# A change to a kernel

A Trainium2 kernel in raw Bass. Each change is traced through the code before it is run; then its result is given, and at the end why.

## The inputs

From the reference program:

~~~python
kernel_name = 'mk_flamingo_gated_d2_seqx_r4_9b6004'
~~~

The reference program's inputs, by name, type and shape:

~~~text
x: float32 [8, 256, 512]
ctx_2048: float32 [8, 256, 512]
g_xattn: float32 [2]
g_ffn: float32 [2]
L0_xattn_q_w: float32 [512, 512]
L0_xattn_q_b: float32 [512]
L0_xattn_k_w: float32 [512, 512]
L0_xattn_k_b: float32 [512]
L0_xattn_v_w: float32 [512, 512]
L0_xattn_v_b: float32 [512]
L0_xattn_k_img_w: float32 [512, 512]
L0_xattn_k_img_b: float32 [512]
L0_xattn_v_img_w: float32 [512, 512]
L0_xattn_v_img_b: float32 [512]
L0_xattn_o_w: float32 [512, 512]
L0_xattn_o_b: float32 [512]
L0_xattn_norm_q_w: float32 [512]
L0_xattn_norm_k_w: float32 [512]
L0_xattn_norm_k_img_w: float32 [512]
L0_ffn_w_gate: float32 [2048, 512]
L0_ffn_w_up: float32 [2048, 512]
L0_ffn_w_down: float32 [512, 2048]
L0_ffn_ln_weight: float32 [2048]
L1_xattn_Wq: float32 [512, 2048]
L1_xattn_Wk: float32 [512, 2048]
L1_xattn_Wv: float32 [512, 2048]
L1_xattn_Wo: float32 [2048, 512]
L1_ffn_ln1_w: float32 [512]
L1_ffn_ln2_w: float32 [512]
L1_ffn_kv_d_w: float32 [512, 128]
L1_ffn_q_d_w: float32 [512, 128]
L1_ffn_k_u_w: float32 [128, 256]
L1_ffn_v_u_w: float32 [128, 512]
L1_ffn_q_u_w: float32 [128, 256]
L1_ffn_rope_k_w: float32 [512, 256]
L1_ffn_rope_q_w: float32 [128, 256]
L1_ffn_o_w: float32 [512, 512]
L1_ffn_sh_gate: float32 [512, 256]
L1_ffn_sh_up: float32 [512, 256]
L1_ffn_sh_down: float32 [256, 512]
L1_ffn_r_gate: float32 [7, 512, 256]
L1_ffn_r_up: float32 [7, 512, 256]
L1_ffn_r_down: float32 [7, 256, 512]
L1_ffn_router_w: float32 [512, 7]
L1_ffn_router_b: float32 [7]
~~~

## The kernel

This version passes the check below. Parts that the changes do not touch are left out, as marked.

~~~python
from contextlib import ExitStack
import numpy as np
import concourse.bass as bass
from concourse import mybir
ALU = mybir.AluOpType
ACT = mybir.ActivationFunctionType
AX = mybir.AxisListType
F32 = mybir.dt.float32
F32R = mybir.dt.float32r
BF16 = mybir.dt.bfloat16
I32 = mybir.dt.int32
U32 = mybir.dt.uint32
P = 128
BATCH, SEQ, D = 8, 256, 512
TOK = BATCH * SEQ
TILES = TOK // P
TB = SEQ // P
C = D // P
# ... lines 19 to 21 left out
RMS_EPS = 1e-6
def f32(ap):
    return ap.bitcast(F32)
# ... lines 25 to 35 left out
        self.eng, self.sem, self.begun, self.base, self.n = eng, sem, begun, 0, 0
    def turn(self, base):
        self.base, self.n = base, 0
    def step(self, ins):
        ins.then_inc(self.sem, 1)
        self.n += 1
# ... lines 42 to 53 left out
class Norm:
    def __init__(self, nc, tag, x, begun, place):
# ... lines 56 to 59 left out
        self.stats_done, self.steps = nc.alloc_semaphore(f"{tag}_ln_stats_done"), nc.alloc_semaphore(f"{tag}_ln_steps")
# ... lines 61 to 78 left out
def chunks(bank):
    return bank.rearrange("p (c q) -> p c q", c=C)
class Attention:
    def __init__(self, nc, ctx, tag, begun, ident, units, scale, turned_buffers, causal=False):
# ... lines 83 to 85 left out
        def sb(name, shape, dt=F32):
            return ctx.enter_context(nc.sbuf_tensor(f"{tag}_{name}", shape, dt))
        self.prob = sb("prob", [P, 2, 4, SEQ])
        self.prob_t = sb("prob_t", [P, turned_buffers, TB, 4, SEQ])
        self.peak, self.neg_peak, self.mass, self.inv_mass = (sb(n, [P, 2, 4]) for n in ("peak", "neg_peak", "mass", "inv_mass"))
        self.s_ps = ctx.enter_context(nc.psum_tensor(f"{tag}_s_ps", [P, 4, SEQ], F32))
        self.t_ps = ctx.enter_context(nc.psum_tensor(f"{tag}_t_ps", [P, TB, 512], F32))
        self.o_ps = ctx.enter_context(nc.psum_tensor(f"{tag}_o_ps", [P, 2, 512], F32))
        def sem(name):
            return nc.alloc_semaphore(f"{tag}_{name}")
# ... lines 96 to 98 left out
        self.o_ready, self.o_hi_done, self.o_lo_done = sem("o_ready"), sem("o_hi_done"), sem("o_lo_done")
    def keys(self, u):
        return P if self.causal and u % 2 == 0 else SEQ
    def key_tiles(self, u):
        return self.keys(u) // P
    def scores(self, pe, b, u, q_of, k_of, mask=None, ident_b=None):
# ... lines 105 to 114 left out
    def find_peak(self, dve, b, u, scale=None):
# ... lines 116 to 127 left out
    def exponentials(self, act, b, u, scale=None):
# ... lines 129 to 168 left out
        buf = (par * self.groups + g) % self.buffers
        to = self.prob_t[:, buf, t, :, (u % TB) * P:(u % TB + 1) * P]
        of = self.t_ps[:, t, :].rearrange("p (j q) -> p j q", j=4)
# ... lines 172 to 180 left out
        buf = (par * self.groups + g) % self.buffers
# ... lines 182 to 184 left out
    def output_high(self, act, b, g, to, of):
        act.wait_ge(self.o_ready, b * self.groups + g + 1)
        act.activation(to, of, ACT.Copy).then_inc(self.o_hi_done, 1)
    def output_low(self, dve, b, g, to, high, of):
        dve.wait_ge(self.o_hi_done, b * self.groups + g + 1)
        dve.tensor_tensor(to, of, f32(high), ALU.subtract).then_inc(self.o_lo_done, 1)
def image_attention(nc, x_res, ident, begun, x_in, ctx_t, w_t, rows, gate):
    tag = "a"
    HD = D // NH
    SCALE = float(HD) ** -0.5
    QB, KB, VB, OB, NQ, NK = range(6)
    WQ, WK, WV, WO = range(4)
    CHAIN = 1 + 9
    with ExitStack() as ctx:
        def sb(name, shape, dt=F32):
            return ctx.enter_context(nc.sbuf_tensor(f"{tag}_{name}", shape, dt))
        def sem(name):
            return nc.alloc_semaphore(f"{tag}_{name}")
        w_hi = [sb(f"w_hi{n}", [P, C, D], F32R) for n in range(4)]
        w_lo = [sb(f"w_lo{n}", [P, C, D], F32R) for n in range(4)]
        row = sb("row", [P, 6, D])
        gate_sb, gain = sb("gate_sb", [P, 1]), sb("gain", [P, 1])
        ctx_f = sb("ctx_f", [P, C, SEQ])
        ctx_hi, ctx_lo = sb("ctx_hi", [P, C, SEQ], F32R), sb("ctx_lo", [P, C, SEQ], F32R)
        xt_hi, xt_lo = sb("xt_hi", [P, C, SEQ], F32R), sb("xt_lo", [P, C, SEQ], F32R)
        xn, qf, kf = sb("xn", [P, TB, D]), sb("qf", [P, TB, D]), sb("kf", [P, TB, D])
        qt_hi, qt_lo = sb("qt_hi", [P, C, SEQ], F32R), sb("qt_lo", [P, C, SEQ], F32R)
        kt_hi, kt_lo = sb("kt_hi", [P, C, SEQ], F32R), sb("kt_lo", [P, C, SEQ], F32R)
        v = sb("v", [P, 2, TB, D])
        prob = sb("prob", [P, 2, 4, TB, SEQ])
# ... lines 215 to 256 stand in the diff
        def free_of(name, s):
            return ring_free[use_of[name, s] % 2]
        def await_ready(eng, name, s):
            eng.wait_ge(ring_ready, use_of[name, s] + 1)
        def await_free(eng, name, s):
            eng.wait_ge(free_of(name, s), use_of[name, s] // 2 + 1)
        @block.sync
        def _(sp):
# ... lines 265 to 278 stand in the diff
                sp.dma_start(ctx_f[:, :, :], ctx_t[s]).then_inc(ctx_in, 16)
        @block.gpsimd
        def _(pool):
            def context_low(s):
                pool.wait_ge(ctx_hi_done, s + 1)
                if s > 0:
                    await_ready(pool, "v1", s - 1)
                pool.tensor_tensor(ctx_lo[:, :, :], ctx_f[:, :, :], f32(ctx_hi[:, :, :]), ALU.subtract).then_inc(ctx_lo_done, 1)
            def add_row(s):
                pool.wait_ge(xn_done, TB * s + TB)
                for t in range(TB):
                    ins = pool.tensor_tensor(x_res[:, s * TB + t, :], x_res[:, s * TB + t, :], row[:, OB, :], ALU.add)
                ins.then_inc(row_added, 1)
# ... lines 292 to 328 stand in the diff
                n = use_of[name, s]
                if n >= 2:
                    pe.wait_ge(ring_free[n % 2], n // 2)
                emit(ring[:, n % 2, :]).then_inc(ring_ready, 1)
            def turned(of):
                def emit(bank):
                    for c in range(C):
                        mm = pe.transpose(bank[:, c * P:(c + 1) * P], of[:, c * P:(c + 1) * P], ident[:, :])
                    return mm
                return emit
            def projected(hi, lo, n, t):
                def emit(bank):
# ... lines 341 to 345 left out
            def keys(s, t):
                if t == 0:
                    pe.wait_ge(ctx_lo_done, s + 1)
                use(f"k{t}", s, projected(ctx_hi, ctx_lo, WK, t))
            def values(s, t):
                use(f"v{t}", s, projected(ctx_hi, ctx_lo, WV, t))
            def queries(s, t):
                if t == 0:
# ... lines 354 to 371 stand in the diff
                        mm = pe.transpose(bank[:, t * P:(t + 1) * P], neg_peak[:, t, :], ident[:, :])
                    return mm
                pe.wait_ge(peak_done, C * i + C)
                use("mt", i, emit)
            def scores(s, c):
                if c == 0:
# ... lines 378 to 383 left out
                for t in range(TB):
                    tok = slice(t * P, (t + 1) * P)
                    for n, (q, k) in enumerate(((qt_hi, kt_lo), (qt_hi, kt_hi), (qt_lo, kt_hi))):
                        for j in range(4):
                            mine = slice(HD * j, HD * (j + 1))
                            mm = pe.matmul(s_ps[:, j, t, :], q[mine, c, tok], k[mine, c, :], start=n == 0, stop=n == 2)
# ... lines 390 to 395 stand in the diff
                for t in range(TB):
                    tok = slice(t * P, (t + 1) * P)
                    for n, (k, q) in enumerate(((kt_lo, qt_hi), (kt_hi, qt_hi), (kt_hi, qt_lo))):
                        for j in range(4):
                            mine = slice(HD * j, HD * (j + 1))
                            pe.matmul(s_ps[:, j, t, :], k[mine, c, tok], q[mine, c, :], start=n == 0, stop=False)
                    for j in range(4):
                        mine = slice(HD * j, HD * (j + 1))
                        mm = pe.matmul(s_ps[:, j, t, :], pick[mine, c, :], peak_t[mine, :], start=False, stop=True)
                mm.then_inc(st_ready, 1)
            def weigh(i, c):
                n = C * i + c
# ... lines 408 to 452 stand in the diff
                    weigh(i, 1)
                    masses(i, 0)
                if nxt:
                    queries(i + 1, 1)
# ... lines 457 to 498 stand in the diff
                    await_ready(act, "v1", s - 1)
                act.activation(ctx_hi[:, :, :], ctx_f[:, :, :], ACT.Copy).then_inc(ctx_hi_done, 1)
            def peaks(i):
                await_ready(act, "mt", i)
# ... lines 503 to 522 stand in the diff
                    act.wait_ge(k_squared, TB * s + 1)
                if s > 0:
                    act.wait_ge(q_squared, TB * s)
                act.activation(junk[:, :], kf[:, t, :], ACT.Square, accum_out=k_sum[:, t:t + 1]).then_inc(k_squared, 1)
            def square_query(s, t):
                await_free(act, f"q{t}", s)
# ... lines 529 to 531 left out
                act.activation(junk[:, :], qf[:, t, :], ACT.Square, accum_out=q_sum[:, t:t + 1]).then_inc(q_squared, 1)
            def exponentials(i, c):
                n = C * i + c
                act.wait_ge(st_ready, n + 1)
                if n >= 2:
                    act.wait_ge(w_ready, n - 1)
                    act.wait_ge(fold_done, n - 1)
# ... lines 539 to 599 stand in the diff
                    dve.bn_stats(stats[:, t, :], x_res[:, s * TB + t, :]).then_inc(stats_done, 1)
                dve.wait_ge(stats_done, TB * s + TB)
                for t in range(TB):
                    ins = dve.bn_aggr(agg[:, t, :], stats[:, t, :])
                return ins
            def normalise(s):
                if s > 0:
                    await_ready(dve, "xt1", s - 1)
                for t in range(TB):
                    dve.tensor_scalar(xn[:, t, :], x_res[:, s * TB + t, :], agg[:, t, 0:1], kx_rstd[:, TB + t:TB + t + 1],
                                      ALU.subtract, ALU.mult).then_inc(xn_done, 1)
            def key_scales(s):
                kx_chain.turn((CHAIN + 2) * (s + 1))
                if here(s + 1):
                    kx_chain.step(spread(s + 1))
                    kx_chain.wait()
# ... lines 616 to 622 stand in the diff
                kx_chain.wait()
                inverse_sqrt(dve, kx_chain, kx_rstd[:, :], kx_var[:, :], kx_tmp[:, :])
                kx_chain.wait()
            def scale_keys(s):
                for t in range(TB):
                    dve.scalar_tensor_tensor(kf[:, t, :], kf[:, t, :], kx_rstd[:, t:t + 1], row[:, NQ, :], ALU.mult,
                                             ALU.mult).then_inc(k_hat_done, 1)
# ... lines 630 to 636 stand in the diff
            def scale_queries(s):
                for t in range(TB):
                    dve.tensor_scalar(qf[:, t, :], qf[:, t, :], q_rstd[:, t:t + 1], SCALE, ALU.mult, ALU.mult).then_inc(q_hat_done, 1)
            def biased(name, s, to, n):
                await_ready(dve, name, s)
                dve.tensor_tensor(to, bank_of(name, s), row[:, n, :], ALU.add).then_inc(free_of(name, s), 1)
# ... lines 643 to 646 left out
            def value(s, t):
                biased(f"v{t}", s, v[:, s % 2, t, :], VB)
            def low(name, s, t, to, high, done):
                dve.wait_ge(done, TB * s + t + 1)
                cols = slice(t * P, (t + 1) * P)
                dve.tensor_tensor(to[:, :, cols], chunks(bank_of(f"{name}{t}", s)), f32(high[:, :, cols]),
                                  ALU.subtract).then_inc(free_of(f"{name}{t}", s), 1)
            def find_peak(s, c):
                dve.wait_ge(s_ready, C * s + c + 1)
                if s > 0:
# ... lines 657 to 740 stand in the diff
    NB = F // 512
    WEIGHTS = D * F
    with ExitStack() as ctx:
        def sb(name, shape, dt=F32):
            return ctx.enter_context(nc.sbuf_tensor(f"b_{name}", shape, dt))
        def sem(name):
            return nc.alloc_semaphore(f"b_{name}")
        wq = [sb(f"wq{n}", [P, WEIGHTS // P], BF16) for n in range(3)]
        w_mean = sb("w_mean", [P, 3])
        gate_sb, gain = sb("gate_sb", [P, 1]), sb("gain", [P, 1])
# ... lines 751 to 753 left out
        with ExitStack() as prep:
            raw = [prep.enter_context(nc.sbuf_tensor(f"b_raw{n}", [P, WEIGHTS // P], F32)) for n in range(3)]
            ones = prep.enter_context(nc.sbuf_tensor("b_ones", [P, P], F32))
            part, scale = (prep.enter_context(nc.sbuf_tensor(f"b_{n}", [P, 3], F32)) for n in ("part", "scale"))
            total = prep.enter_context(nc.psum_tensor("b_total", [P, 512], F32))
            w_in = [sem(f"w_in{n}") for n in range(3)]
            small_in, summed, ones_done, total_ready, scaled, spread, rounded = (
# ... lines 761 to 806 left out
        xn = sb("xn", [P, TB, D])
# ... lines 808 to 824 left out
        d_ps = ctx.enter_context(nc.psum_tensor("b_d_ps", [P, 512], F32))
        steps, xn_done, spread_x, xq_done, xt_ready, xqt_done = (sem(n) for n in ("steps", "xn_done", "spread_x", "xq_done", "xt_ready", "xqt_done"))
# ... lines 827 to 1012 left out
            def add_to_x(n, par):
                dve.wait_ge(d_ready, n + 1)
                dve.wait_ge(down_done, n + 1)
                x = tile_of(x_res, n)
                dve.scalar_tensor_tensor(x, d_ps[:, :], down_scale[:, par:par + 1], x, ALU.mult, ALU.add).then_inc(x_done, 1)
# ... lines 1018 to 1042 left out
    HD = 2048 // NH
# ... lines 1044 to 1047 left out
        def sb(name, shape, dt=F32):
            return ctx.enter_context(nc.sbuf_tensor(f"cn_{name}", shape, dt))
        def sem(name):
            return nc.alloc_semaphore(f"cn_{name}")
        xn, xt = sb("xn", [P, 2, TB, D]), sb("xt", [P, 2, C, SEQ])
        norm_of = Norm(nc, "cn", x_res, begun, ctx.enter_context)
        bank = ctx.enter_context(nc.psum_tensor("cn_bank", [P, 2, TB, 512], F32))
        xn_done, turned, copied, stored = sem("xn_done"), sem("turned"), sem("copied"), [sem("stored0"), sem("stored1")]
# ... lines 1056 to 1105 left out
        def sb(name, shape, dt=F32):
            return ctx.enter_context(nc.sbuf_tensor(f"c_{name}", shape, dt))
        def sem(name):
            return nc.alloc_semaphore(f"c_{name}")
        w_hi = [sb(f"w_hi{n}", [P, C, D], F32R) for n in range(4)]
        w_lo = [sb(f"w_lo{n}", [P, C, D], F32R) for n in range(4)]
        raw = sb("raw", [P, 2, C, D])
        gate_sb, gain = sb("gate_sb", [P, 1]), sb("gain", [P, 1])
        xt_f, ctx_f = sb("xt_f", [P, C, SEQ]), sb("ctx_f", [P, C, SEQ])
        xt_hi, xt_lo = sb("xt_hi", [P, C, SEQ], F32R), sb("xt_lo", [P, C, SEQ], F32R)
        ctx_hi, ctx_lo = sb("ctx_hi", [P, C, SEQ], F32R), sb("ctx_lo", [P, C, SEQ], F32R)
        qt, kt = sb("qt", [P, 2, 4, SEQ]), sb("kt", [P, 2, 4, SEQ])
        v = sb("v", [P, 2, TB, 4 * HD])
        o_hi, o_lo = sb("o_hi", [P, 4, SEQ], F32R), sb("o_lo", [P, 4, SEQ], F32R)
        att = Attention(nc, ctx, "c", begun, ident, TB, SCALE, 1)
        ring = ctx.enter_context(nc.psum_tensor("c_ring", [P, 2, 512], F32))
        gate_in, w_in, w_hi_done, w_lo_done, gain_done = sem("gate_in"), [sem("w_in0"), sem("w_in1")], sem("w_hi_done"), sem("w_lo_done"), sem("gain_done")
        xt_in, ctx_in, xt_hi_done, xt_lo_done = sem("xt_in"), sem("ctx_in"), sem("xt_hi_done"), sem("xt_lo_done")
        ctx_hi_done, ctx_lo_done, ring_ready, ring_free = sem("ctx_hi_done"), sem("ctx_lo_done"), sem("ring_ready"), sem("ring_free")
# ... lines 1125 to 1181 left out
            def context_low(n):
                pool.wait_ge(ctx_hi_done, n + 1)
                pool.tensor_tensor(ctx_lo[:, :, :], ctx_f[:, :, :], f32(ctx_hi[:, :, :]), ALU.subtract).then_inc(ctx_lo_done, 1)
# ... lines 1185 to 1199 left out
            def use(k0, k, emit, first=False, count=1):
                pe.wait_ge(ring_free, k0 if first else k0 + (k - 1))
                emit(ring[:, k % 2, :]).then_inc(ring_ready, count)
# ... lines 1203 to 1271 left out
            def weights_high(g, n):
                act.wait_ge(w_in[n % 2], g * 32 + (16 * (n // 2) + 16))
                act.activation(w_hi[n][:, :, :], raw[:, n % 2], ACT.Copy).then_inc(w_hi_done, 1)
# ... lines 1275 to 1312 left out
            def weights_low(g, n):
                dve.wait_ge(w_hi_done, g * 4 + n + 1)
                dve.tensor_tensor(w_lo[n][:, :, :], raw[:, n % 2], f32(w_hi[n][:, :, :]), ALU.subtract).then_inc(w_lo_done, 1)
# ... lines 1316 to 1353 left out
    HD = D // NH
# ... lines 1355 to 1363 left out
        def sb(name, shape, dt=F32):
            return ctx.enter_context(nc.sbuf_tensor(f"d_{name}", shape, dt))
        def sem(name):
            return nc.alloc_semaphore(f"d_{name}")
        w_hi, w_lo = sb("w_hi", [P, W], F32R), sb("w_lo", [P, W], F32R)
# ... lines 1369 to 1378 left out
            w_in, small_in, w_hi_done, zeroed, masked = (sem(n) for n in ("w_in", "small_in", "w_hi_done", "zeroed", "masked"))
# ... lines 1380 to 1425 left out
        kf, qf = sb("kf", [P, TB, NH, HD]), sb("qf", [P, TB, NH, HD])
        rot = sb("rot", [P, 2, NH, RD])
        q_head = sb("q_head", [P, 4, C, SEQ])
        kt = sb("kt", [P, C, SEQ])
        v = sb("v", [P, 2, TB, D])
        o_hi, o_lo = sb("o_hi", [P, C, SEQ], F32R), sb("o_lo", [P, C, SEQ], F32R)
# ... lines 1432 to 1455 left out
            def use(k0, k, emit, count=1):
                if not isinstance(k0, int) or k0 + k >= 2:
                    pe.wait_ge(ring_free, k0 + (k - 1))
                emit(ring[:, k % 2, :]).then_inc(ring_ready, count)
            def turned(of):
                def emit(bank):
                    for c in range(C):
                        mm = pe.transpose(bank[:, c * P:(c + 1) * P], of[:, c * P:(c + 1) * P], ident[:, :])
                    return mm
# ... lines 1465 to 1516 left out
            def weigh(b, u, par):
                if u % 2 == 0 and u >= 2:
                    att.weigh(pe, b, u // 2 - 1, par, lambda g, j, t: v[:, par, t, (4 * g + j) * HD:(4 * g + j + 1) * HD],
                              lambda g, j: att.o_ps[HD * j:HD * (j + 1), g % 2, 0:SEQ], 2)
# ... lines 1521 to 1669 left out
    I = w_dram.shape[2] // (3 * C)
# ... lines 1671 to 1674 left out
        def sb(name, shape, dt=F32, of=None):
            return (of or ctx).enter_context(nc.sbuf_tensor(f"e_{name}", shape, dt))
        def sem(name):
            return nc.alloc_semaphore(f"e_{name}")
        rt_hi, rt_lo = sb("rt_hi", [P, C, TOK], F32R), sb("rt_lo", [P, C, TOK], F32R)
        raw = sb("raw", [P, W])
        w_hi, w_lo = sb("w_hi", [P, 2, W], F32R), sb("w_lo", [P, 2, W], F32R)
        share = sb("share", [P, TILES, EXPERTS])
        gate_sb, gain = sb("gate_sb", [P, 1]), sb("gain", [P, 1])
        w_in, w_hi_done, w_lo_done, gate_in = sem("w_in"), sem("w_hi_done"), sem("w_lo_done"), sem("gate_in")
# ... lines 1685 to 1693 left out
            prob, rank, place, first, second = (sb(n, [P, TILES, SLOTS], F32, prep) for n in ("prob", "rank", "place", "first", "second"))
# ... lines 1695 to 2066 left out
~~~

## The check

Each version is built for the chip and then run in the instruction-level simulator with its race detector on. The run must end, and the outputs must be finite and agree with the reference within bounds. A version can fail by a data race, a semaphore race, a deadlock, NaN or inf, wrong values, a read of memory that it has not written, or a refusal by the build. The simulator fills memory that was never written with NaN and refuses most reads of bytes that still belong to an earlier tile. The race detector takes semaphore waits and drains, with what follows from them, as order. Queue order serves between TensorE's matmuls and transposes, except in the row-tile case below; on another engine it does not order a compute instruction's write after an earlier compute instruction's read, whatever the distance. It also counts as data races, when nothing orders them, two engines on one PSUM bank and 32-partition quadrant, reads included; two matmuls from different row tiles of one tiling mode into one bank and quadrant; and two Pool instructions in which different Q7 cores both read or both write the same 16 partitions, the cores being counted from each operand's start partition. A wait on an engine's compute instruction covers its earlier compute instructions. Most reads of SBUF or PSUM bytes last written under another tensor's name are refused, padding included.

## Change 1, to the kernel above

~~~diff
--- before.py
+++ after.py
@@ -215,42 +215,46 @@
         fold = sb("fold", [P, 2, 4, SEQ])
         o_hi, o_lo = sb("o_hi", [P, C, SEQ], F32R), sb("o_lo", [P, C, SEQ], F32R)
         o_f, inv_mass = sb("o_f", [P, 2, SEQ]), sb("inv_mass", [P, SEQ])
+        share, spread_f = sb("share", [P, 2, HD]), sb("spread", [P, 2, P])
+        eps = sb("eps", [P, TB])
         neg_peak = sb("neg_peak", [P, TB, P])
         peak_t = sb("peak_t", [P, SEQ], F32R)
-        pick_f, pick = sb("pick_f", [P, C, P]), sb("pick", [P, C, P], F32R)
-        ones = sb("ones", [P, HD])
+        pick_f, pick = fold[:, 0, 0:2, :].rearrange("p a (b n) -> p (a b) n", b=2), sb("pick", [P, C, P], F32R)
         stats, agg = sb("stats", [P, TB, 6]), sb("agg", [P, TB, 2])
         kx_var, kx_rstd, kx_tmp = (sb(n, [P, 2 * TB]) for n in ("kx_var", "kx_rstd", "kx_tmp"))
         q_var, q_rstd, q_tmp = (sb(n, [P, TB]) for n in ("q_var", "q_rstd", "q_tmp"))
         k_sum, q_sum = sb("k_sum", [P, TB]), sb("q_sum", [P, TB])
         junk = sb("junk", [P, D], BF16)
+        raw_q = fold[:, :, :, :].rearrange("p a j s -> p (a j s)").rearrange("p (c n) -> p c n", c=C)
         raw = prob[:, :, :, :, :].rearrange("p a j t s -> p a (j t s)").rearrange("p a (c n) -> p a c n", c=C)
         s_ps = ctx.enter_context(nc.psum_tensor(f"{tag}_s_ps", [P, 4, TB, SEQ], F32))
-        o_ps = ctx.enter_context(nc.psum_tensor(f"{tag}_o_ps", [P, 2, 2, SEQ], F32))
+        o_ps = ctx.enter_context(nc.psum_tensor(f"{tag}_o_ps", [P, C, SEQ], F32))
         ring = ctx.enter_context(nc.psum_tensor(f"{tag}_ring", [P, 2, 512], F32))
-        x_in0, x_in1, x_rest, ctx_in, rows_in = sem("x_in0"), sem("x_in1"), sem("x_rest"), sem("ctx_in"), sem("rows_in")
+        x_in0, x_in1, x_rest, ctx_in = sem("x_in0"), sem("x_in1"), sem("x_rest"), sem("ctx_in")
+        biases_in, rows_in, gate_in = sem("biases_in"), sem("rows_in"), sem("gate_in")
         w_in = [sem(f"w_in{n}") for n in range(4)]
-        w_hi_done, w_lo_done, row_done, gain_done = sem("w_hi_done"), sem("w_lo_done"), sem("row_done"), sem("gain_done")
-        blanked, picked, pick_done, ones_done = sem("blanked"), sem("picked"), sem("pick_done"), sem("ones_done")
+        w_hi_done, w_lo_done = [sem(f"w_hi_done{n}") for n in range(4)], [sem(f"w_lo_done{n}") for n in range(4)]
+        row_done, gain_done, eps_done = sem("row_done"), sem("gain_done"), sem("eps_done")
+        blanked, picked, pick_done, spread_done = sem("blanked"), sem("picked"), sem("pick_done"), sem("spread_done")
         ctx_hi_done, ctx_lo_done = sem("ctx_hi_done"), sem("ctx_lo_done")
         ring_ready, ring_free = sem("ring_ready"), [sem("ring_free0"), sem("ring_free1")]
         xn_done, xt_hi_done, k_hat_done, q_hat_done = sem("xn_done"), sem("xt_hi_done"), sem("k_hat_done"), sem("q_hat_done")
         kt_hi_done, qt_hi_done, k_squared, q_squared = sem("kt_hi_done"), sem("qt_hi_done"), sem("k_squared"), sem("q_squared")
         s_ready, peak_done, st_ready, exp_done = sem("s_ready"), sem("peak_done"), sem("st_ready"), sem("exp_done")
-        fold_done, w_ready, l_ready = sem("fold_done"), sem("w_ready"), sem("l_ready")
-        inverted, o_done, o_hi_done, o_lo_done = sem("inverted"), sem("o_done"), sem("o_hi_done"), sem("o_lo_done")
+        fold_done, w_ready = sem("fold_done"), sem("w_ready")
+        o_raw_done, o_hi_done, o_lo_done = sem("o_raw_done"), sem("o_hi_done"), sem("o_lo_done")
         row_added, x_done, kx_steps, q_steps, stats_done = (
             sem("row_added"), sem("x_done"), sem("kx_steps"), sem("q_steps"), sem("stats_done"))
         block = ctx.enter_context(nc.Block())
         def here(s):
             return 0 <= s < BATCH
         TURNS = range(-2, BATCH)
-        PLACES = (("mt", 0), ("xt0", 1), ("xt1", 1), ("v0", 1), ("q0", 1), ("q1", 1), ("kt0", 1), ("kt1", 1), ("qt0", 1), ("qt1", 1),
-                  ("v1", 1), ("o0", 0), ("o1", 0), ("k0", 2), ("k1", 2))
-        use_of = {}
+        PLACES = (("mt", 0), ("xt0", 1), ("xt1", 1), ("v0", 1), ("v1", 1), ("q0", 1), ("m0", 0), ("q1", 1), ("n0", 0), ("kt0", 1),
+                  ("kt1", 1), ("qt0", 1), ("qt1", 1), ("m1", 0), ("k0", 2), ("n1", 0), ("k1", 2), ("o0", 0), ("o1", 0))
+        use_of = {("xt0", 0): 0, ("xt1", 0): 1}
         for i in TURNS:
             for name, ahead in PLACES:
-                if here(i + ahead):
+                if here(i + ahead) and (name, i + ahead) not in use_of:
                     use_of[name, i + ahead] = len(use_of)
         def bank_of(name, s):
             return ring[:, use_of[name, s] % 2, :]
@@ -265,14 +269,16 @@
             sp.dma_start(x_res[:, 0:TB, :], x_in[:, 0:TB, :]).then_inc(x_in0, 16)
             sp.dma_start(ctx_f[:, :, :], ctx_t[0]).then_inc(ctx_in, 16)
             sp.dma_start(raw[:, 0], w_t[WK]).then_inc(w_in[WK], 16)
-            sp.dma_start(row[:, :, :], rows).then_inc(rows_in, 16)
-            sp.dma_start(gate_sb[:, :], gate).then_inc(rows_in, 16)
+            sp.dma_start(row[:, 0:3, :], rows[:, 0:3, :]).then_inc(biases_in, 16)
             sp.dma_start(raw[:, 1], w_t[WV]).then_inc(w_in[WV], 16)
+            sp.wait_ge(pick_done, 1)
+            sp.dma_start(raw_q, w_t[WQ]).then_inc(w_in[WQ], 16)
+            sp.dma_start(row[:, 3:6, :], rows[:, 3:6, :]).then_inc(rows_in, 16)
+            sp.dma_start(gate_sb[:, :], gate).then_inc(gate_in, 16)
             sp.dma_start(x_res[:, TB:2 * TB, :], x_in[:, TB:2 * TB, :]).then_inc(x_in1, 16)
-            sp.wait_ge(w_lo_done, 1)
-            sp.dma_start(raw[:, 0], w_t[WQ]).then_inc(w_in[WQ], 16)
-            sp.wait_ge(w_lo_done, 2)
-            sp.dma_start(raw[:, 1], w_t[WO]).then_inc(w_in[WO], 16)
+            sp.wait_ge(ctx_lo_done, 1)
+            sp.wait_ge(w_lo_done[WK], 1)
+            sp.dma_start(raw[:, 0], w_t[WO]).then_inc(w_in[WO], 16)
             sp.dma_start(x_res[:, 2 * TB:, :], x_in[:, 2 * TB:, :]).then_inc(x_rest, 16)
             for s in range(1, BATCH):
                 sp.wait_ge(ctx_lo_done, s)
@@ -292,37 +298,52 @@
             def fold_keys(i, c):
                 n = C * i + c
                 pool.wait_ge(exp_done, 2 * n + 2)
+                if n == 0:
+                    pool.wait_ge(w_lo_done[WQ], 1)
                 if n >= 2:
-                    pool.wait_ge(l_ready, n - 1)
+                    await_ready(pool, f"m{(n - 2) % C // 2}", (n - 2) // C)
                 pool.tensor_tensor(fold[:, n % 2], prob[:, n % 2, :, 0, :], prob[:, n % 2, :, 1, :], ALU.add).then_inc(fold_done, 1)
-            def output_low(i, c):
-                n = C * i + c
-                pool.wait_ge(o_hi_done, n + 1)
-                pool.tensor_tensor(o_lo[:, c, :], o_f[:, n % 2, :], f32(o_hi[:, c, :]), ALU.subtract).then_inc(o_lo_done, 1)
-            pool.memset(ones[:, :], 1.0).then_inc(ones_done, 1)
-            pool.memset(neg_peak[:, :, :], 0.0).then_inc(ones_done, 1)
-            pool.memset(pick_f[:, :, :], 0.0).then_inc(blanked, 1)
-            pool.wait_ge(blanked, 1)
-            for c in range(C):
+            def output_low(i, h):
+                pool.wait_ge(o_hi_done, 2 * i + h + 1)
+                pool.tensor_tensor(o_lo[:, 2 * h:2 * h + 2, :], o_f[:, :, :], f32(o_hi[:, 2 * h:2 * h + 2, :]),
+                                   ALU.subtract).then_inc(o_lo_done, 1)
+            pool.memset(eps[:, :], RMS_EPS).then_inc(eps_done, 1)
+            pool.memset(neg_peak[:, :, :], 0.0).then_inc(blanked, 1)
+            pool.memset(pick_f, 0.0).then_inc(blanked, 1)
+            pool.memset(spread_f[:, :, :], 0.0).then_inc(blanked, 1)
+            pool.memset(share[:, :, :], 1.0).then_inc(blanked, 1)
+            pool.wait_ge(blanked, 4)
+            for j in range(4):
+                if j > 0:
+                    pool.wait_ge(picked, C * j)
+                for c in range(C):
+                    pool.affine_select(out=pick_f[:, c, :], in_=pick_f[:, c, :], compare_op=ALU.not_equal, fill=1.0,
+                                       base=-(HD * j + c), pattern=[[0, P]], channel_multiplier=1).then_inc(picked, 1)
+            for r in range(2):
                 for j in range(4):
-                    ins = pool.affine_select(out=pick_f[:, c, 32 * j:32 * j + 32], in_=pick_f[:, c, 32 * j:32 * j + 32],
-                                             compare_op=ALU.not_equal, fill=1.0, base=-c, pattern=[[0, 32]], channel_multiplier=1)
-            ins.then_inc(picked, 1)
+                    mine = slice(HD * j, HD * (j + 1))
+                    pool.affine_select(out=spread_f[:, r, mine], in_=spread_f[:, r, mine], compare_op=ALU.not_equal, fill=1.0,
+                                       base=-(HD * j + r), pattern=[[0, HD]], channel_multiplier=1)
+                ins = pool.memset(share[:, r, 1 - r:2 - r], 0.0)
+            ins.then_inc(spread_done, 1)
+            context_low(0)
+            pool.wait_ge(w_hi_done[WV], 1)
+            pool.tensor_tensor(w_lo[WV][:, :, :], raw[:, 1], f32(w_hi[WV][:, :, :]), ALU.subtract).then_inc(w_lo_done[WV], 1)
+            pool.wait_ge(row_done, 2)
+            add_row(0)
             for i in TURNS:
                 if here(i):
                     fold_keys(i, 0)
                     fold_keys(i, 1)
+                if i >= -1 and here(i + 2):
+                    context_low(i + 2)
+                if i >= -1 and here(i + 2):
+                    add_row(i + 2)
+                if here(i):
+                    fold_keys(i, 2)
+                    fold_keys(i, 3)
                     output_low(i, 0)
-                    fold_keys(i, 2)
                     output_low(i, 1)
-                    fold_keys(i, 3)
-                    output_low(i, 2)
-                    output_low(i, 3)
-                if here(i + 2):
-                    context_low(i + 2)
-                    if i + 2 == 0:
-                        pool.wait_ge(row_done, 2)
-                    add_row(i + 2)
         @block.tensor
         def _(pe):
             def use(name, s, emit):
@@ -354,18 +375,15 @@
                     await_free(pe, "xt0", s)
                     await_free(pe, "xt1", s)
                 use(f"q{t}", s, projected(xt_hi, xt_lo, WQ, t))
-            def turn_x(s):
-                pe.wait_ge(xn_done, TB * s + TB)
-                for t in range(TB):
-                    use(f"xt{t}", s, turned(xn[:, t, :]))
-            def turn_keys(s):
-                for t in range(TB):
-                    pe.wait_ge(k_hat_done, TB * s + t + 1)
-                    use(f"kt{t}", s, turned(kf[:, t, :]))
-            def turn_queries(s):
-                for t in range(TB):
-                    pe.wait_ge(q_hat_done, TB * s + t + 1)
-                    use(f"qt{t}", s, turned(qf[:, t, :]))
+            def turn_x(s, t):
+                pe.wait_ge(xn_done, TB * s + t + 1)
+                use(f"xt{t}", s, turned(xn[:, t, :]))
+            def turn_keys(s, t):
+                pe.wait_ge(k_hat_done, TB * s + t + 1)
+                use(f"kt{t}", s, turned(kf[:, t, :]))
+            def turn_queries(s, t):
+                pe.wait_ge(q_hat_done, TB * s + t + 1)
+                use(f"qt{t}", s, turned(qf[:, t, :]))
             def turn_peaks(i):
                 def emit(bank):
                     for t in range(TB):
@@ -390,6 +408,7 @@
                 mm.then_inc(s_ready, 1)
             def turned_scores(i, c):
                 if c == 0:
+                    pe.wait_ge(pick_done, 1)
                     await_free(pe, "mt", i)
                 else:
                     pe.wait_ge(exp_done, 2 * (C * i + c))
@@ -408,45 +427,61 @@
                 if c == 0:
                     await_free(pe, "v0", i)
                     await_free(pe, "v1", i)
+                if c % 2 == 0 and i > 0:
+                    pe.wait_ge(o_raw_done, 2 * (i - 1) + c // 2 + 1)
                 pe.wait_ge(exp_done, 2 * n + 2)
-                if n >= 2:
-                    pe.wait_ge(o_done, n - 1)
                 for t in range(TB):
                     for j in range(4):
                         head = slice((4 * c + j) * HD, (4 * c + j + 1) * HD)
-                        mm = pe.matmul(o_ps[HD * j:HD * (j + 1), n % 2, 0, :], v[:, i % 2, t, head], prob[:, n % 2, j, t, :],
+                        mm = pe.matmul(o_ps[HD * j:HD * (j + 1), c, :], v[:, i % 2, t, head], prob[:, n % 2, j, t, :],
                                        start=t == 0, stop=t == TB - 1)
                 mm.then_inc(w_ready, 1)
-            def masses(i, c):
-                n = C * i + c
-                pe.wait_ge(fold_done, n + 1)
-                for j in range(4):
-                    mm = pe.matmul(o_ps[HD * j:HD * (j + 1), n % 2, 1, :], ones[:, :], fold[:, n % 2, j, :], start=True, stop=True)
-                mm.then_inc(l_ready, 1)
+            def masses(i, h):
+                def emit(bank):
+                    for r in range(2):
+                        n = C * i + 2 * h + r
+                        for j in range(4):
+                            mm = pe.matmul(bank[HD * j:HD * (j + 1), 0:SEQ], share[:, r, :], fold[:, n % 2, j, :], start=r == 0, stop=r == 1)
+                    return mm
+                pe.wait_ge(fold_done, C * i + 2 * h + 2)
+                use(f"m{h}", i, emit)
+            def inverses(i, h):
+                def emit(bank):
+                    for r in range(2):
+                        mm = pe.matmul(bank[:, r * SEQ:(r + 1) * SEQ], spread_f[:, r, :], inv_mass[:, :], start=True, stop=True)
+                    return mm
+                await_free(pe, f"m{h}", i)
+                use(f"n{h}", i, emit)
             def outputs(i, t):
                 if t == 0:
-                    pe.wait_ge(o_lo_done, C * i + C)
+                    pe.wait_ge(o_lo_done, 2 * i + 2)
                 use(f"o{t}", i, projected(o_hi, o_lo, WO, t))
             pe.wait_ge(begun, 1)
-            pe.wait_ge(ones_done, 2)
+            pe.wait_ge(blanked, 4)
+            pe.wait_ge(spread_done, 1)
+            turn_x(0, 0)
+            turn_x(0, 1)
             for i in TURNS:
                 now, nxt = here(i), here(i + 1)
                 if now:
                     turn_peaks(i)
-                    if i == 0:
-                        pe.wait_ge(pick_done, 1)
+                if i >= 0 and nxt:
+                    turn_x(i + 1, 0)
+                if now:
                     turned_scores(i, 0)
+                if i >= 0 and nxt:
+                    turn_x(i + 1, 1)
                 if nxt:
-                    turn_x(i + 1)
                     if i == -1:
-                        pe.wait_ge(w_lo_done, 2)
+                        pe.wait_ge(w_lo_done[WV], 1)
                     values(i + 1, 0)
                 if now:
                     turned_scores(i, 1)
                     weigh(i, 0)
                 if nxt:
+                    values(i + 1, 1)
                     if i == -1:
-                        pe.wait_ge(w_lo_done, 3)
+                        pe.wait_ge(w_lo_done[WQ], 1)
                     queries(i + 1, 0)
                 if now:
                     turned_scores(i, 2)
@@ -457,42 +492,44 @@
                 if now:
                     turned_scores(i, 3)
                     weigh(i, 2)
+                    inverses(i, 0)
+                if nxt:
+                    turn_keys(i + 1, 0)
+                if now:
+                    weigh(i, 3)
+                if nxt:
+                    turn_keys(i + 1, 1)
+                    turn_queries(i + 1, 0)
+                    turn_queries(i + 1, 1)
+                if now:
                     masses(i, 1)
                 if nxt:
-                    turn_keys(i + 1)
-                if now:
-                    weigh(i, 3)
-                    masses(i, 2)
+                    scores(i + 1, 0)
+                if here(i + 2):
+                    if i == -2:
+                        pe.wait_ge(w_lo_done[WK], 1)
+                    keys(i + 2, 0)
                 if nxt:
-                    turn_queries(i + 1)
-                if now:
-                    masses(i, 3)
+                    scores(i + 1, 1)
+                if now:
+                    inverses(i, 1)
+                if here(i + 2):
+                    keys(i + 2, 1)
                 if nxt:
-                    values(i + 1, 1)
-                    scores(i + 1, 0)
+                    scores(i + 1, 2)
                 if now:
                     if i == 0:
-                        pe.wait_ge(w_lo_done, 4)
+                        pe.wait_ge(w_lo_done[WO], 1)
                     outputs(i, 0)
                 if nxt:
-                    scores(i + 1, 1)
+                    scores(i + 1, 3)
                 if now:
                     outputs(i, 1)
-                if nxt:
-                    scores(i + 1, 2)
-                if here(i + 2):
-                    if i == -2:
-                        pe.wait_ge(w_lo_done, 1)
-                    keys(i + 2, 0)
-                if nxt:
-                    scores(i + 1, 3)
-                if here(i + 2):
-                    keys(i + 2, 1)
         @block.scalar
         def _(act):
-            def weights_high(n, buf):
+            def weights_high(n, of):
                 act.wait_ge(w_in[n], 16)
-                act.activation(w_hi[n][:, :, :], raw[:, buf], ACT.Copy).then_inc(w_hi_done, 1)
+                act.activation(w_hi[n][:, :, :], of, ACT.Copy).then_inc(w_hi_done[n], 1)
             def context_high(s):
                 act.wait_ge(ctx_in, 16 * s + 16)
                 if s > 0:
@@ -503,20 +540,17 @@
                 if i > 0:
                     act.wait_ge(st_ready, C * i)
                 act.activation(peak_t[:, :], bank_of("mt", i)[:, 0:SEQ], ACT.Copy).then_inc(free_of("mt", i), 1)
-            def x_high(s):
-                for t in range(TB):
-                    await_ready(act, f"xt{t}", s)
-                    if s > 0:
-                        await_ready(act, "q1", s - 1)
-                    act.activation(xt_hi[:, :, t * P:(t + 1) * P], chunks(bank_of(f"xt{t}", s)), ACT.Copy).then_inc(xt_hi_done, 1)
-            def keys_high(s):
-                for t in range(TB):
-                    await_ready(act, f"kt{t}", s)
-                    act.activation(kt_hi[:, :, t * P:(t + 1) * P], chunks(bank_of(f"kt{t}", s)), ACT.Copy).then_inc(kt_hi_done, 1)
-            def queries_high(s):
-                for t in range(TB):
-                    await_ready(act, f"qt{t}", s)
-                    act.activation(qt_hi[:, :, t * P:(t + 1) * P], chunks(bank_of(f"qt{t}", s)), ACT.Copy).then_inc(qt_hi_done, 1)
+            def x_high(s, t):
+                await_ready(act, f"xt{t}", s)
+                if s > 0:
+                    await_ready(act, "q1", s - 1)
+                act.activation(xt_hi[:, :, t * P:(t + 1) * P], chunks(bank_of(f"xt{t}", s)), ACT.Copy).then_inc(xt_hi_done, 1)
+            def keys_high(s, t):
+                await_ready(act, f"kt{t}", s)
+                act.activation(kt_hi[:, :, t * P:(t + 1) * P], chunks(bank_of(f"kt{t}", s)), ACT.Copy).then_inc(kt_hi_done, 1)
+            def queries_high(s, t):
+                await_ready(act, f"qt{t}", s)
+                act.activation(qt_hi[:, :, t * P:(t + 1) * P], chunks(bank_of(f"qt{t}", s)), ACT.Copy).then_inc(qt_hi_done, 1)
             def square_key(s, t):
                 await_free(act, f"k{t}", s)
                 if t == 1:
@@ -539,61 +573,71 @@
                 for half in range(2):
                     js = slice(2 * half, 2 * half + 2)
                     act.activation(prob[:, n % 2, js], s_ps[:, js], ACT.Exp).then_inc(exp_done, 1)
-            def output_high(i, c):
-                n = C * i + c
-                if c == 0 and i > 0:
+            def output_raw(i, h):
+                act.wait_ge(w_ready, C * i + 2 * h + 2)
+                if 2 * i + h > 0:
+                    act.wait_ge(o_lo_done, 2 * i + h)
+                act.activation(o_f[:, :, :], o_ps[:, 2 * h:2 * h + 2, :], ACT.Copy).then_inc(o_raw_done, 1)
+            def output_high(i, h):
+                if h == 0 and i > 0:
                     await_ready(act, "o1", i - 1)
-                act.wait_ge(o_done, n + 1)
-                act.activation(o_hi[:, c, :], o_f[:, n % 2, :], ACT.Copy).then_inc(o_hi_done, 1)
-            act.wait_ge(rows_in, 32)
+                await_free(act, f"n{h}", i)
+                act.activation(o_hi[:, 2 * h:2 * h + 2, :], o_f[:, :, :], ACT.Copy).then_inc(o_hi_done, 1)
+            act.wait_ge(picked, 4 * C)
+            act.activation(pick[:, :, :], pick_f, ACT.Copy).then_inc(pick_done, 1)
+            context_high(0)
+            x_high(0, 0)
+            x_high(0, 1)
+            weights_high(WK, raw[:, 0])
+            weights_high(WV, raw[:, 1])
+            weights_high(WQ, raw_q)
+            act.wait_ge(gate_in, 16)
             act.activation(gain[:, :], gate_sb[:, :], ACT.Tanh).then_inc(gain_done, 1)
-            context_high(0)
-            weights_high(WK, 0)
-            act.wait_ge(picked, 1)
-            act.activation(pick[:, :, :], pick_f[:, :, :], ACT.Copy).then_inc(pick_done, 1)
-            weights_high(WV, 1)
             for i in TURNS:
                 now, nxt = here(i), here(i + 1)
                 if now:
                     peaks(i)
+                if i >= 0 and nxt:
+                    x_high(i + 1, 0)
+                if now:
                     exponentials(i, 0)
-                if nxt:
-                    x_high(i + 1)
-                if i == -1:
-                    weights_high(WQ, 0)
+                if i >= 0 and nxt:
+                    x_high(i + 1, 1)
                 if nxt:
                     square_key(i + 1, 0)
                     square_key(i + 1, 1)
                 if now:
                     exponentials(i, 1)
+                if i >= -1 and here(i + 2):
+                    context_high(i + 2)
                 if nxt:
                     square_query(i + 1, 0)
                 if now:
                     exponentials(i, 2)
+                    output_raw(i, 0)
+                if nxt:
+                    square_query(i + 1, 1)
+                if now:
+                    exponentials(i, 3)
+                if nxt:
+                    keys_high(i + 1, 0)
+                if now:
                     output_high(i, 0)
                 if nxt:
-                    square_query(i + 1, 1)
-                if now:
-                    exponentials(i, 3)
+                    keys_high(i + 1, 1)
+                    queries_high(i + 1, 0)
+                    queries_high(i + 1, 1)
+                if i == -1:
+                    weights_high(WO, raw[:, 0])
+                if now:
+                    output_raw(i, 1)
                     output_high(i, 1)
-                if nxt:
-                    keys_high(i + 1)
-                if now:
-                    output_high(i, 2)
-                if nxt:
-                    queries_high(i + 1)
-                if now:
-                    output_high(i, 3)
-                if i == -1:
-                    weights_high(WO, 1)
-                if i >= -1 and here(i + 2):
-                    context_high(i + 2)
         @block.vector
         def _(dve):
             kx_chain, q_chain = Chain(dve, kx_steps, begun), Chain(dve, q_steps, begun)
-            def weights_low(n, buf, k):
-                dve.wait_ge(w_hi_done, k)
-                dve.tensor_tensor(w_lo[n][:, :, :], raw[:, buf], f32(w_hi[n][:, :, :]), ALU.subtract).then_inc(w_lo_done, 1)
+            def weights_low(n, of):
+                dve.wait_ge(w_hi_done[n], 1)
+                dve.tensor_tensor(w_lo[n][:, :, :], of, f32(w_hi[n][:, :, :]), ALU.subtract).then_inc(w_lo_done[n], 1)
             def spread(s):
                 dve.wait_ge((x_in0, x_in1, x_rest)[min(s, 2)], 16)
                 for t in range(TB):
@@ -616,7 +660,7 @@
                     dve.tensor_scalar(kx_var[:, TB:], agg[:, :, 1], LN_EPS, None, ALU.add)
                 if s >= 0:
                     dve.wait_ge(k_squared, TB * s + TB)
-                    ins = dve.tensor_scalar(kx_var[:, 0:TB], k_sum[:, :], 1.0 / D, RMS_EPS, ALU.mult, ALU.add)
+                    ins = dve.scalar_tensor_tensor(kx_var[:, 0:TB], k_sum[:, :], 1.0 / D, eps[:, :], ALU.mult, ALU.add)
                 else:
                     ins = dve.memset(kx_var[:, 0:TB], 1.0)
                 kx_chain.step(ins)
@@ -630,7 +674,7 @@
             def query_scales(s):
                 dve.wait_ge(q_squared, TB * s + TB)
                 q_chain.turn(CHAIN * s + s)
-                q_chain.step(dve.tensor_scalar(q_var[:, :], q_sum[:, :], 1.0 / D, RMS_EPS, ALU.mult, ALU.add))
+                q_chain.step(dve.scalar_tensor_tensor(q_var[:, :], q_sum[:, :], 1.0 / D, eps[:, :], ALU.mult, ALU.add))
                 q_chain.wait()
                 inverse_sqrt(dve, q_chain, q_rstd[:, :], q_var[:, :], q_tmp[:, :])
                 q_chain.wait()
@@ -657,84 +701,84 @@
                     await_ready(dve, "mt", s - 1)
                 dve.tensor_reduce(neg_peak[:, :, c::HD].rearrange("p t j -> p j t"), s_ps[:, :, :, :], AX.X, ALU.max,
                                   negate=True).then_inc(peak_done, 1)
-            def divide(i, c):
-                n = C * i + c
-                dve.wait_ge(w_ready, n + 1)
-                dve.wait_ge(l_ready, n + 1)
-                if n > 0:
-                    dve.wait_ge(o_done, n)
-                dve.reciprocal(inv_mass[:, :], o_ps[:, n % 2, 1, :]).then_inc(inverted, 1)
-                dve.wait_ge(inverted, n + 1)
-                if n >= 2:
-                    dve.wait_ge(o_lo_done, n - 1)
-                dve.tensor_tensor(o_f[:, n % 2, :], o_ps[:, n % 2, 0, :], inv_mass[:, :], ALU.mult).then_inc(o_done, 1)
+            def invert(i, h):
+                await_ready(dve, f"m{h}", i)
+                if 2 * i + h > 0:
+                    await_ready(dve, f"n{1 - h}", i - 1 + h)
+                dve.reciprocal(inv_mass[:, :], bank_of(f"m{h}", i)[:, 0:SEQ]).then_inc(free_of(f"m{h}", i), 1)
+            def divide(i, h):
+                await_ready(dve, f"n{h}", i)
+                dve.wait_ge(o_raw_done, 2 * i + h + 1)
+                dve.tensor_tensor(o_f[:, :, :], o_f[:, :, :], bank_of(f"n{h}", i).rearrange("p (r q) -> p r q", r=2),
+                                  ALU.mult).then_inc(free_of(f"n{h}", i), 1)
             def add_to_x(i, t):
                 await_ready(dve, f"o{t}", i)
                 dve.wait_ge(row_added, i + 1)
                 x = x_res[:, i * TB + t, :]
                 dve.scalar_tensor_tensor(x, bank_of(f"o{t}", i), gain[:, 0:1], x, ALU.mult, ALU.add).then_inc(free_of(f"o{t}", i), 1)
+            dve.wait_ge(eps_done, 1)
             key_scales(-1)
             normalise(0)
-            dve.wait_ge(rows_in, 32)
-            dve.wait_ge(gain_done, 1)
-            dve.tensor_scalar(row[:, OB, :], row[:, OB, :], gain[:, 0:1], None, ALU.mult).then_inc(row_done, 1)
-            dve.tensor_tensor(row[:, NQ, :], row[:, NQ, :], row[:, NK, :], ALU.mult).then_inc(row_done, 1)
-            dve.wait_ge(row_done, 2)
-            weights_low(WK, 0, 1)
+            for t in range(TB):
+                low("xt", 0, t, xt_lo, xt_hi, xt_hi_done)
+            weights_low(WK, raw[:, 0])
+            dve.wait_ge(biases_in, 16)
             for i in TURNS:
                 now, nxt, after = here(i), here(i + 1), here(i + 2)
+                if i >= 0 and nxt:
+                    low("xt", i + 1, 0, xt_lo, xt_hi, xt_hi_done)
+                    low("xt", i + 1, 1, xt_lo, xt_hi, xt_hi_done)
+                if i == -1:
+                    weights_low(WQ, raw_q)
                 if nxt:
-                    for t in range(TB):
-                        low("xt", i + 1, t, xt_lo, xt_hi, xt_hi_done)
-                if i == -1:
-                    weights_low(WV, 1, 2)
-                if nxt:
+                    value(i + 1, 0)
+                    if i == -1:
+                        dve.wait_ge(rows_in, 16)
+                        dve.wait_ge(gain_done, 1)
+                        dve.tensor_tensor(row[:, NQ, :], row[:, NQ, :], row[:, NK, :], ALU.mult).then_inc(row_done, 1)
+                        dve.tensor_scalar(row[:, OB, :], row[:, OB, :], gain[:, 0:1], None, ALU.mult).then_inc(row_done, 1)
+                        dve.wait_ge(row_done, 2)
                     key_scales(i + 1)
                     scale_keys(i + 1)
-                    value(i + 1, 0)
-                if i == -1:
-                    weights_low(WQ, 0, 3)
-                if nxt:
+                    value(i + 1, 1)
                     query(i + 1, 0)
-                if now:
-                    divide(i, 0)
+                if i >= -1 and after:
+                    normalise(i + 2)
+                if now:
+                    invert(i, 0)
                 if nxt:
                     query(i + 1, 1)
                     query_scales(i + 1)
                 if now:
-                    divide(i, 1)
+                    divide(i, 0)
                 if nxt:
                     scale_queries(i + 1)
-                    for t in range(TB):
-                        low("kt", i + 1, t, kt_lo, kt_hi, kt_hi_done)
-                if now:
-                    divide(i, 2)
+                    low("kt", i + 1, 0, kt_lo, kt_hi, kt_hi_done)
+                    low("kt", i + 1, 1, kt_lo, kt_hi, kt_hi_done)
+                    low("qt", i + 1, 0, qt_lo, qt_hi, qt_hi_done)
+                    low("qt", i + 1, 1, qt_lo, qt_hi, qt_hi_done)
+                if now:
+                    invert(i, 1)
+                if i == -1:
+                    weights_low(WO, raw[:, 0])
                 if nxt:
-                    for t in range(TB):
-                        low("qt", i + 1, t, qt_lo, qt_hi, qt_hi_done)
-                if now:
-                    divide(i, 3)
-                if i == -1:
-                    weights_low(WO, 1, 4)
-                if nxt:
-                    value(i + 1, 1)
                     find_peak(i + 1, 0)
-                if now:
-                    add_to_x(i, 0)
-                if nxt:
-                    find_peak(i + 1, 1)
-                if now:
-                    add_to_x(i, 1)
-                if nxt:
-                    find_peak(i + 1, 2)
                 if after:
                     key(i + 2, 0)
                 if nxt:
-                    find_peak(i + 1, 3)
+                    find_peak(i + 1, 1)
+                if now:
+                    divide(i, 1)
                 if after:
                     key(i + 2, 1)
-                if i >= -1 and after:
-                    normalise(i + 2)
+                if nxt:
+                    find_peak(i + 1, 2)
+                if now:
+                    add_to_x(i, 0)
+                if nxt:
+                    find_peak(i + 1, 3)
+                if now:
+                    add_to_x(i, 1)
 def quantised_ffn(nc, x_res, ident, begun, w_dram, ln_row, gate):
     F = 2048
     FC = F // P
~~~

### Trace

1. The diff in order, without judgement.
   - Buffers: `share`, `spread_f`, `eps` are new. `pick_f` becomes a view of `fold[:, 0, 0:2]` and `raw_q` a view of all of `fold`. `ones` goes. `o_ps` becomes `[P, C, SEQ]`.
   - Semaphores: `w_hi_done`/`w_lo_done` become lists. `biases_in`, `gate_in`, `eps_done`, `spread_done`, `o_raw_done` are new; `l_ready`, `inverted`, `o_done` and `ones_done` go.
   - `PLACES`: `m0,n0,m1,n1` join the ring; `xt0,xt1` of 0 are preset to uses 0 and 1.
   - SP: row DMA split, WQ into `raw_q`, WO into `raw[:, 0]`.
   - Pool: new constants, `w_lo[WV]`, reordered folds, two-chunk `output_low`.
   - PE: `masses` into the ring, `inverses` new, order moved.
   - Act: `output_raw` new, `output_high` per half.
   - DVE: `invert` and `divide` per half, eps as a tensor, `normalise` earlier.

2. Space. `o_ps` is 4*256*4 = 4 KiB, two banks as before; with `s_ps` (4 banks) and `ring` (2) that is 8. SBUF shrinks: +256 +1024 +8 against -2048 -128.

3. Does PE's use order equal `use_of`? Turn i on PE: mt, xt0, xt1, v0, v1, q0, m0, q1, n0, kt0, kt1, qt0, qt1, m1, k0, n1, k1, o0, o1. `PLACES` lists exactly that. Start: xt0=0, xt1=1 before the loop, then at i=-2 k0=2, k1=3; at i=-1 v0=4, v1=5, q0=6, q1=7. At i=7: mt, m0, n0, m1, n1, o0, o1 on both sides.

4. Does DVE free in that order? Its turn: xt0, xt1, v0, v1, q0, m0, q1, n0, kt0, kt1, qt0, qt1, m1, k0, n1, k1, o0, o1; mt is freed by Act. Each use n waits `ring_free[n % 2]` for n//2, so increments on one parity are serial. No semaphore race.

5. `pick_f` inside `fold`. Pool memsets, `pool.wait_ge(blanked, 4)`, then 16 selects, with `picked` waits between j passes on the same columns. Row HD*j+c is filled, matching peak column `c::HD` of `neg_peak`. Act waits `picked, 4 * C` = 16 and copies; SP waits `pick_done, 1` before the WQ DMA. All is one tensor name. Fold's first write waits `w_lo_done[WQ]`, which follows Act's read through `w_hi_done[WQ]`. This closes.

6. `raw` shares `prob`. Can `exponentials(0, 0)` overwrite WO before `weights_low(WO, raw[:, 0])` reads it? There is no direct wait. Exp waits `st_ready`, PE waited `peak_done` 4, and DVE's `find_peak(0, 0)` follows `weights_low(WO)`; a wait on an engine's compute instruction covers its earlier compute instructions. For `raw[:, 1]`, PE waits `w_lo_done[WV]` before `values(0, 0)`, ahead of `st_ready`. Both close.

7. Masses. `share[:, 0, 1]` and `share[:, 1, 0]` are zero, so row HD*j+0 holds chunk 2h's mass, row HD*j+1 chunk 2h+1's, other rows their sum; all are positive. `start=r == 0` is issued per 32-partition quadrant, and the Trainium skill's PSUM page bounds the zero region to bank times quadrants written, so the j groups do not clear one another. `spread_f` picks row HD*j+r. In `inverses`, the second `start=True` clears bits in the bank but not the finished data in columns 0..255. Values are right.

8. `inv_mass` reuse: `invert(i, 1)` waits n0 of i, `invert(i, 0)` waits n1 of i-1. PE's read waits `await_free` of m. Ordered.

9. `o_ps` bank 0 holds chunks 0,1 and bank 1 chunks 2,3. Act's `output_raw(i, 0)` waits w_ready 4i+2 while PE writes bank 1 for chunks 2,3. `weigh(i, 0)` waits `o_raw_done` 2i-1, and c=2 waits 2i. With i=1: 1 and 2, both reads of turn 0. No bank meeting.

10. `o_f`, one buffer: raw write, DVE multiply (waits `o_raw_done` 2i+h+1), Act copy (waits n free), Pool subtract (waits `o_hi_done`), next raw write waits `o_lo_done` 2i+h. For (0,1): 1; (1,0): 2. `o_hi` rewriting waits o1 of i-1, and Pool inherits that through `o_hi_done`. Ordered.

11. Folds: n=4i+2 and 4i+3 wait m0(i), n=4i+4 and 4i+5 wait m1(i). Slot n%2 was read by that group. `prob` reuse keeps `w_ready` and `fold_done` n-1.

12. Is there a cycle in turn i? Pool's `add_row(i + 2)` stands before folds 2,3 and waits `normalise(i + 2)`; DVE runs that after `query(i + 1, 0)` and before `invert(i, 0)`. q0 precedes m0 on PE and needs no later fold. `context_low(i + 2)` needs Act's `context_high` after `exponentials(i, 1)` and v1(i+1), after `weigh(i, 0)`. Act's exp 3 needs turned_scores 3, after q1, which needs only q0 freed. kt1 needs n0 freed, and `divide(i, 0)` needs `o_raw_done`, issued by Act before exp 3, plus `query_scales` on `square_query(i+1, 1)`, also before. `output_raw(i, 1)` needs `output_low(i, 0)`, after fold 3. `output_high(i, 1)` needs n1, after scores(i+1, 1), which need find_peak 0. The left-out lines of `scores` cannot be checked; exp 3 is already complete there through `fold_done` 4i+4. No cycle.

13. Startup. SP's pick_done wait needs Pool and Act only. Act's `x_high(0)` needs PE, which waits `blanked` 4, `spread_done` 1, and `xn_done` from DVE's first lines. WK's low follows, then keys use slots 2,3 after xt freed. Pool's `add_row(0)` waits `row_done` 2, made by DVE after v0(0), which needs `w_lo[WV]` issued earlier on Pool. No cycle.

14. `normalise` moved up: `xn` waits xt1(s-1); `agg` rewritten by the next `key_scales` comes after DVE's low of xt1, which follows PE's `xn_done` 2s+2. `eps` is waited through `eps_done`. KB, QB, VB come under `biases_in`; OB, NQ, NK under `rows_in`. `gain` is waited by `gain_done`.

15. `kf`, `qf`, `kt_hi`, `qt_hi`, `v`: k0(i+2) follows kt1(i+1) on PE, kt0(i+1) follows turned_scores(i, 3), and v0(i+1) follows weigh(i-1, 3). The moves keep these orders.

16. Every suspicion closed. The riskiest new access is the WQ DMA over `fold`, closed by `sp.wait_ge(pick_done, 1)` and `pool.wait_ge(w_lo_done[WQ], 1)`. What stays unseen is the `scores` wait lines and the semaphore total, which grows by several. The forecast is a pass.

Verdict before the run: it passes the check (chance of passing: 83 in 100).

### Result

The version passed the check. It also gave the right result on a Trainium2 chip.

## Why change 1 passed

A near version failed with a data race:

~~~text
RaceCondition: Single-core race (core 0)
READ(a_fold) without proper synchronization with prior op WRITE(a_fold) which is Pool instruction #13, but this READ is only synchronized with Pool instructions through #12.
Prior Instruction I-108 :  PL TensorScalarAffineSelect out=[dt.float32@a_fold_set:[[2048, 128], [1, 128]]] in=[R[Pool_val_1065353216_109], dt.float32@a_fold_set:[[2048, 128], [1, 128]]] base=0 pattern=[[0, 128]] channel_multiplier=1 compare_op=AluOpType.not_equal fill_value=nan 
[cut]
~~~

From that version to this one:

~~~diff
--- before.py
+++ after.py
@@ -314,9 +314,10 @@
             pool.memset(share[:, :, :], 1.0).then_inc(blanked, 1)
             pool.wait_ge(blanked, 4)
-            for c in range(C):
-                for j in range(4):
-                    ins = pool.affine_select(out=pick_f[:, c, :], in_=pick_f[:, c, :], compare_op=ALU.not_equal, fill=1.0,
-                                             base=-(HD * j + c), pattern=[[0, P]], channel_multiplier=1)
-            ins.then_inc(picked, 1)
+            for j in range(4):
+                if j > 0:
+                    pool.wait_ge(picked, C * j)
+                for c in range(C):
+                    pool.affine_select(out=pick_f[:, c, :], in_=pick_f[:, c, :], compare_op=ALU.not_equal, fill=1.0,
+                                       base=-(HD * j + c), pattern=[[0, P]], channel_multiplier=1).then_inc(picked, 1)
             for r in range(2):
                 for j in range(4):
@@ -583,5 +584,5 @@
                 await_free(act, f"n{h}", i)
                 act.activation(o_hi[:, 2 * h:2 * h + 2, :], o_f[:, :, :], ACT.Copy).then_inc(o_hi_done, 1)
-            act.wait_ge(picked, 1)
+            act.wait_ge(picked, 4 * C)
             act.activation(pick[:, :, :], pick_f, ACT.Copy).then_inc(pick_done, 1)
             context_high(0)
~~~

The easiest place to break is the build of `pick_f`. Sixteen `affine_select` instructions edit it in place, and the four that share a c cover the same 128 columns, so each pass reads what the previous pass wrote. `if j > 0: pool.wait_ge(picked, C * j)` waits for 4, 8 and 12, with `.then_inc(picked, 1)` on every select. Act copies after `act.wait_ge(picked, 4 * C)`, which is 16.

The near version had no wait between selects and incremented `picked` once, on the last. Its message names as prior write I-108, a `TensorScalarAffineSelect` with `base=0`. By `base=-(HD * j + c)` that is c = 0, j = 0. The unsynchronised READ is not named; likely it is the next select, c = 0, j = 1, since Act's read waited for the last select.

The deciding rule comes from the message: Pool queue order does not order a read after an earlier Pool write. The Trainium skill's GPSIMD page warns of reading partitions that a different core wrote. Here each core would reread its own partitions, so the checker asks for more than that page does. The near version on a chip: not run.

The `spread_f` selects need no such wait: each has its own columns, after `pool.wait_ge(blanked, 4)`.

The trace in hindsight. The forecast was right. Step 5 decided it: "16 selects" with "`picked` waits between j passes on the same columns" is the point on which the near version failed, though step 16 names the WQ DMA over `fold` as the riskiest access instead.

One phrase is false. Step 13 says "keys use slots 2,3"; k0 and k1 of batch 0 are uses 2 and 3, and `n % 2` puts them in ring slots 0 and 1.

Step 12 left the unprinted lines of `scores` open, and step 16 added the semaphore total, a net growth of 7. The pass settles both for the build and the simulator, and the chip run gave the right result.

To carry over. When a constant is built by several in-place Pool instructions over the same columns, check that each pass comes after a wait or an explicit drain that covers the previous pass's writes, and that the final reader waits for the full new count.
